# A change to a kernel

A Trainium2 kernel in raw Bass. Each change is traced through the code before it is run; then its result is given, and at the end why.

## The inputs

From the reference program:

~~~python
kernel_name = 'mk_adaln_d1_jaxref_r8_40161d'
_drawn_inputs = setup_inputs
def setup_inputs(seed: int=0):
    np.random.seed(seed)
    _w = jnp.asarray
    def _L0_attn_setup():
        import jax, jax.numpy as jnp
        import numpy as np
        B, L, E, H = (4, 128, 128, 16)
        D = E // H
        SPARSITY = 0.4
        NEG_INF = jnp.float32(-1e+30)
        key = jax.random.key(seed)
        ks = jax.random.split(key, 8)
        s = 0.02
        return {'hidden_states': jax.random.normal(ks[0], (B, L, E), jnp.float32), 'qkv_w': jax.random.normal(ks[1], (3 * E, E), jnp.float32) * s, 'qkv_b': jax.random.normal(ks[2], (3 * E,), jnp.float32) * s, 'r_w1': jax.random.normal(ks[3], (E // 4, E), jnp.float32) * s, 'r_b1': jax.random.normal(ks[4], (E // 4,), jnp.float32) * s, 'r_w2': jax.random.normal(ks[5], (H, E // 4), jnp.float32) * s, 'r_b2': jax.random.normal(ks[6], (H,), jnp.float32) * s}
    _L0_attn_in = _L0_attn_setup()
    def _L0_ffn_setup():
        import jax, jax.numpy as jnp
        import numpy as np
        B, T, D, E = (4, 128, 128, 8)
        HD = 4 * D
        key = jax.random.key(seed)
        k1, k2, k3, k4 = jax.random.split(key, 4)
        std = 0.5 * D ** (-0.5)
        bound = 3.0 ** 0.5 * std
        x = jax.random.normal(k1, (B, T, D), dtype=jnp.float32)
        router_w = jax.random.normal(k2, (E, D), dtype=jnp.float32) * 0.02
        expert_fc = jax.random.uniform(k3, (E, D, HD), dtype=jnp.float32, minval=-bound, maxval=bound)
        expert_proj = jax.random.normal(k4, (E, D, HD), dtype=jnp.float32) * 0.02
        return {'x': x, 'router_w': router_w, 'expert_fc': expert_fc, 'expert_proj': expert_proj}
    _L0_ffn_in = _L0_ffn_setup()
    _L0_c = _w((lambda *s: np.random.randn(*s).astype(np.float32) * 0.05)(1, 128))
    _L0_wmod = _w((lambda *s: np.random.randn(*s).astype(np.float32) * 0.05)(128, 6 * 128) * 128 ** (-0.5))
    _d = {'L0_attn_hidden_states': _L0_attn_in['hidden_states'], 'L0_attn_qkv_w': _L0_attn_in['qkv_w'], 'L0_attn_qkv_b': _L0_attn_in['qkv_b'], 'L0_attn_r_w1': _L0_attn_in['r_w1'], 'L0_attn_r_b1': _L0_attn_in['r_b1'], 'L0_attn_r_w2': _L0_attn_in['r_w2'], 'L0_attn_r_b2': _L0_attn_in['r_b2'], 'L0_ffn_router_w': _L0_ffn_in['router_w'], 'L0_ffn_expert_fc': _L0_ffn_in['expert_fc'], 'L0_ffn_expert_proj': _L0_ffn_in['expert_proj'], 'L0_c': _L0_c, 'L0_wmod': _L0_wmod}
    _x0 = _d['L0_attn_hidden_states']
    _d['L0_attn_hidden_states'] = jax.random.normal(jax.random.fold_in(jax.random.key(seed), 1), (1, 2048, 128), dtype=_x0.dtype)
    del _x0
    return _d
def setup_inputs(seed=0):
    import zlib
    import numpy as np
    out = dict(_drawn_inputs(seed))
    spreads = {}
    factors = {'L0_attn_qkv_w': 8.0,
     'L0_attn_qkv_b': 8.0,
     'L0_attn_r_w1': 8.0,
     'L0_attn_r_b1': 8.0,
     'L0_attn_r_w2': 8.0}
    for name, (base, spread) in spreads.items():
        noise = np.random.default_rng([zlib.crc32(name.encode()), seed]).standard_normal(out[name].shape)
        drawn = base * np.exp(spread * noise) if base else spread * noise
        out[name] = jnp.asarray(drawn.astype(out[name].dtype))
    for name, factor in factors.items():
        out[name] = (out[name] * factor).astype(out[name].dtype)
    return out
~~~

## The kernel

This version passes the check below. Parts that the changes do not touch are left out, as marked.

~~~python
import itertools
from contextlib import ExitStack
import concourse.bass as bass
from concourse import mybir
P = 128
F32 = mybir.dt.float32
BF16 = mybir.dt.bfloat16
FP16 = mybir.dt.float16
I32 = mybir.dt.int32
U32 = mybir.dt.uint32
ALU = mybir.AluOpType
ACT = mybir.ActivationFunctionType
AX = mybir.AxisListType
L = 2048
E = 128
H = 16
D = E // H
KEEP = int(L * 0.4)
NT = L // P
NP = H // 2
RH = E // 4
EPS = 1e-5
REM = KEEP - 6 * P
GAP = P - REM
BLOCKS = 7
SHARED = 3
STEPS = 13
EVEN_ORDER = [0, 1, 2, 4, 5, 6, 3]
ODD_ORDER = [3, 0, 1, 2, 4, 5, 6]
STEP_BLOCK = EVEN_ORDER + ODD_ORDER[1:]
NOT_KEPT = 1023.0
PARTS = 3
KROWS = 6 * D
SROWS = KROWS + PARTS
SUNITS = 64
TURNED = [4, 5, 6, 0, 1, 2]
STEP_COLUMN = [TURNED.index(x) for x in EVEN_ORDER[:6]] + [6] + [7 + TURNED.index(x) for x in ODD_ORDER[1:]]
SCORE_COLS = [[(3 * P, 6 * P + REM), (0, 3 * P)], [(10 * P, 13 * P), (6 * P + GAP, 10 * P)]]
LEAD = 46
UNITS = list(range(SUNITS))
for after, kind in ((60, "turn_k"), (54, "turn_m_even"), (22, "turn_m_odd"), (9, "index"), (5, "turn_o")):
    UNITS.insert(after + 1, kind)
RING = 3
NE = 8
HD = 4 * E
SLOT_TILES = NT + NE
assert len(UNITS) % RING == 0
ROUNDS = 11
CHUNKS = 8
CT = L // CHUNKS
def constants():
    import numpy as np
    p = np.arange(P)
    cols = {}
    cols["ident"] = np.eye(P)
    cols["same_head"] = (p[:, None] % H == p[None, :] % H)
    cols["before"] = (p[:, None] % H == p[None, :] % H) & (p[:, None] // H < p[None, :] // H)
    cols["place"] = np.broadcast_to(p, (P, P))
    u, js = np.arange(NT) // CHUNKS, np.arange(NT) % CHUNKS
    cols["token"] = (CT * js + P * u)[None, :] + p[:, None]
    cols["blocks"] = np.broadcast_to(EVEN_ORDER + ODD_ORDER, (P, 2 * BLOCKS))
    add = np.zeros((P, NP, STEPS))
    for i in range(NP):
        add[:, i, :6] = 2 * i
        add[:, i, 7:] = 2 * i + 1
        add[:, i, 6] = np.where(p < REM, 2 * i, np.where(p >= GAP, 2 * i + 1, 1 << 20))
    cols["row_add"] = add.reshape(P, -1)
    lo = np.where(p % H % 2 == 0, SHARED * P + REM, SHARED * P)
    cols["gap_from"] = lo[:, None]
    holds = ((p < REM) | (p >= GAP))
    cols["holds"] = holds[:, None]
    cols["lower"] = (p[:, None] < p[None, :])
    cols["expert"] = np.broadcast_to(np.repeat(np.arange(NE), NT) - NE, (P, NE * NT))
    cols["slot_tile"] = np.broadcast_to(np.repeat(np.arange(SLOT_TILES), NE), (P, SLOT_TILES * NE))
    st = np.zeros((ROUNDS + 1, 4))
    for r in range(ROUNDS):
        st[r] = np.arange(4) * (2.0 ** -4) * 4.0 ** -r
    cols["steps"] = np.broadcast_to(st.reshape(1, -1), (P, 4 * (ROUNDS + 1)))
    at, n = {}, 0
    for k, v in cols.items():
        at[k] = (n, n + v.shape[1])
        n += v.shape[1]
    table = np.concatenate([np.asarray(v, np.float32) for v in cols.values()], axis=1)
    return np.ascontiguousarray(table), at
def has(i, step):
    return not isinstance(i, int) or 0 <= i + step < NP
def product(engine, factor, i):
    return factor * i if isinstance(i, int) else engine.snap(factor * i)
def build(nc, x, w_q, w_kv, b_q, b_kv, w_r1, b_r1, w_r2, b_r2, c_col, wmod, w_route, w_fc, w_proj, const, out):
    _, at = constants()
    NCONST = const.shape[1]
    q_parts_dram = nc.dram_tensor("q_parts_dram", (H, PARTS, D, L), BF16, kind="Internal").ap()
    kv_dram = nc.dram_tensor("kv_dram", (L * H, 2 * D), F32, kind="Internal").ap()
    slots_dram = nc.dram_tensor("slots_dram", (SLOT_TILES * P, E), F32, kind="Internal").ap()
    y_dram = nc.dram_tensor("y_dram", (SLOT_TILES * P, E), F32, kind="Internal").ap()
    with ExitStack() as ctx:
        def sb(name, shape, dt=F32):
            return ctx.enter_context(nc.sbuf_tensor(name, shape, dt))
        def ps(name, shape, dt=F32):
            return ctx.enter_context(nc.psum_tensor(name, shape, dt))
        def sem(name):
            return ctx.enter_context(nc.semaphore(name))
        X = sb("X", [P, NT, E])
        C = sb("C", [P, NCONST])
        WQ = sb("WQ", [P, E])
        WKV = sb("WKV", [P, 2 * E])
        WR1 = sb("WR1", [P, RH])
        WR2 = sb("WR2", [P, 2, P])
        WMOD = sb("WMOD", [P, 6 * E])
        BQ = sb("BQ", [P, 1])
        BKV = sb("BKV", [1, 2 * E])
# ... lines 112 to 125 left out
        XN = sb("XN", [P, NT, E])
        HT = sb("HT", [P, SLOT_TILES * P])
        H1 = sb("H1", [P, 512])
        R0 = sb("R0", [P, CT])
        R = sb("R", [P, CT])
        QBUF = sb("QBUF", [P, 3 * L + PARTS * L // 2])
        QF = QBUF[:, 0:L]
        QR = QBUF[:, L:3 * L].rearrange("p (a l) -> p a l", a=2)
        QP = QBUF[:, 3 * L:].bitcast(BF16).rearrange("p (a l) -> p a l", a=PARTS)
        WE = QBUF[:, 0:NE * 2 * HD].rearrange("p (n c) -> p n c", n=NE)
        KV = sb("KV", [P, NT, 2 * E])
# ... lines 137 to 142 left out
        GT = sb("GT", [P, CT])
        EQ = sb("EQ", [P, CT])
# ... lines 145 to 150 left out
        ABUF = sb("ABUF", [P, 2 * L])
        rP = sb("rP", [P, NT])
        rA = sb("rA", [P, NT])
        BP = sb("BP", [P, 2, 2, NT * BLOCKS], FP16)
        apart = sb("apart", [P, NT, P], FP16)
        A1 = ABUF[:, :].bitcast(FP16).rearrange("p (b e t q) -> p b e t q", b=2, e=2, t=NT)
        B1 = sb("B1", [P, H, NT, BLOCKS], FP16)
        idx = sb("idx", [P, 2, STEPS], I32)
        G = sb("G", [P, 2, STEPS, 2 * D])
        KR = sb("KR", [P, 2, 2, STEPS, D])
        KS = sb("KS", [P, 2, STEPS, 64], BF16)
        RS = sb("RS", [P, 2, P], BF16)
        VS = sb("VS", [P, 2, STEPS, 32])
        KTM = sb("KTM", [P, 2, STEPS * P], BF16)
        KTE = sb("KTE", [P, 2, STEPS * P], BF16)
        QSM = sb("QSM", [P, 2, L], BF16)
        QSE = sb("QSE", [P, 2, L], BF16)
        identb = sb("identb", [P, P], BF16)
        MXU = sb("MXU", [P, 2, SUNITS])
        NM = sb("NM", [P, 3, 2 * NT])
        SM = sb("SM", [P, 2, PARTS, NT], BF16)
        MT = sb("MT", [PARTS * NT, 2, P], BF16)
        PR = sb("PR", [P, 2, L])
# ... lines 174 to 177 left out
        OS = sb("OS", [P, 512])
        REC = sb("REC", [P, 4, 4, 2])
        AT = sb("AT", [P, NT, E])
# ... lines 181 to 185 left out
        WROUTE = sb("WROUTE", [P, NE])
# ... lines 187 to 189 left out
        LM = sb("LM", [P, 4, NT])
        LE = KTM[:, 0, 0:2 * 6 * P].bitcast(F32).rearrange("p (a c) -> p a c", a=6)
        OH = sb("OH", [P, NE, NT])
        OHB = sb("OHB", [P, NE * NT], BF16)
        TOT = sb("TOT", [P, NE, NT])
        CUM = sb("CUM", [P, 1 + NE * NT])
        EN = sb("EN", [P, 6, NE])
        ENI = sb("ENI", [P, 2, NE], I32)
        SLB = sb("SLB", [P, NE, NT])
        SLC = sb("SLC", [P, NE, NT])
        slotF = sb("slotF", [P, NT])
        slot = sb("slot", [P, NT], I32)
        TE = KTM[:, 1, 0:2 * SLOT_TILES * NE].bitcast(F32).rearrange("p (s e) -> p s e", e=NE)
        TEF = sb("TEF", [P, SLOT_TILES])
        TEI = sb("TEI", [P, SLOT_TILES], I32)
# ... lines 205 to 207 left out
        WB = QSM[:, :, :].bitcast(F32)
        RELU = QSE[:, :, :].bitcast(F32)
        RL, R2 = RELU[:, 0, :].rearrange("p (a c) -> p a c", a=2), RELU[:, 1, :].rearrange("p (a c) -> p a c", a=2)
        WFC, WPROJ = WB[:, :, 0:HD], WB[:, :, HD:]
        YG = XN[:, :, :]
        HS = KV[:, :, :].rearrange("p t c -> p (t c)")[:, 0:SLOT_TILES * P].rearrange("p (t e) -> p t e", e=E)
        H2T = AT[:, :, :].rearrange("p t e -> p (t e)")
        YS = PR[:, :, :].rearrange("p a c -> p (a c)")[:, 0:SLOT_TILES * P].rearrange("p (t e) -> p t e", e=E)
        ST = ps("ST", [P, 2, 1024])
        SC = ps("SC", [P, RING, 512])
        OP = ps("OP", [P, 512])
        MI = SC[:, 2, :]
        def bank(pos):
            return SC[:, pos % RING, :]
        def bank16(pos):
            return SC[:, pos % RING, :].bitcast(BF16)
        def cc(name):
            a, b = at[name]
            return C[:, a:b]
        ident, same_head, before = cc("ident"), cc("same_head"), cc("before")
        token, blocks, row_add, steps = cc("token"), cc("blocks"), cc("row_add"), cc("steps")
# ... lines 229 to 344 left out
        LEAD_UNITS = list(range(36)) + ["turn_m_even"] + list(range(36, LEAD))
        KT1_POS = len(LEAD_UNITS) % RING
        @block.sync
        def _(sp):
# ... lines 349 to 362 left out
            def load_q(dst, i, par, loaded):
                for e in range(2):
                    src = q_parts_dram[bass.ds(2 * i + e, 1), :, :, :].rearrange("h a d l -> (h a d) l")
                    for row, n in ((0, 3), (3, 2), (5, 1)):
                        sp.dma_start(dst[64 * e + D * row:64 * e + D * (row + n), par, :],
                                     src[0:D * n, :]).then_inc(loaded, 16)
            def m_rows(i, par, e):
                sp.wait_ge([mt_even, mt_odd][e], i + 1)
                dst = QSE[64 * e + KROWS:64 * e + SROWS, par, :].rearrange("a (t q) -> a t q", q=P)
                sp.dma_start(dst, MT[:, e, :]).then_inc([mrow_even, mrow_odd][e], 16)
            def feed(i, b):
                if has(i, 1):
                    if has(i, -1):
                        sp.wait_ge(st_filled, 2 * STEPS * i)
                    load_q(QSE, i + 1, 1 - b, [qse_even, qse_odd][1 - b])
                m_rows(i, b, 1)
                if has(i, 2):
                    sp.wait_ge(s_filled, SUNITS * (i + 1))
                    load_q(QSM, i + 2, b, [qsm_even, qsm_odd][b])
                if has(i, 1):
                    m_rows(i + 1, 1 - b, 0)
# ... lines 384 to 387 left out
            feed(0, 0)
            with sp.Fori(1, NP - 4, 2) as i:
                feed(i, 1)
                feed(i + 1, 0)
            for i in range(NP - 3, NP):
                feed(i, i % 2)
            for n, w_part in enumerate((w_fc, w_proj)):
                sp.dma_start(WE[:, :, HD * n:HD * (n + 1)], w_part.rearrange("n p c -> p n c"))\
                    .then_inc(we_in, 16)
# ... lines 397 to 409 left out
        def _(pool):
# ... lines 411 to 439 left out
            def onehot(i, b):
                pool.wait_ge(idx_mm, i - 1)
                pool.wait_ge(prep_ready, i)
                pool.sem_inc(paced, 1)
                nc.gpsimd.tensor_copy(rP[:, :], rF[:, :, bass.ds(2 * i, 1)].rearrange("p t a -> p (t a)"))\
                    .then_inc(places_taken, 1)
                pool.wait_ge(places_taken, i - 1)
                pool.sem_inc(paced, 1)
                for t in range(NT):
                    last = nc.gpsimd.tensor_scalar(A1[:, b, 0, t, :], place16[:, :], rP[:, t:t + 1], None, ALU.is_equal)
                last.then_inc(onehot_ready, 1)
            def gathers(i, b):
                pool.wait_ge(idx_ready, i + 1)
                if has(i, -1):
                    pool.wait_ge(v_ready, i)
                    pool.sem_inc(paced, 1)
                for s in range(STEPS):
                    pool.indirect_dma_start(
                        G[:, b, s, :], None, kv_dram, bass.IndirectOffsetOnAxis(ap=idx[:, b, s:s + 1].bitcast(U32), axis=0),
                        bounds_check=L * H - 1, oob_is_err=False).then_inc(gathered, 16)
            def prep(i, b):
                pool.wait_ge(gathered, 16 * STEPS * (i + 1))
                pool.sem_inc(paced, 1)
                k = G[:, b, :, 0:D]
# ... lines 464 to 466 left out
                def rep(ap, n):
                    return ap.rearrange("p s (a d) -> p s a d", a=1).to_broadcast([P, STEPS, n, D])
                def stack(c, n):
                    return KS[:, b, :, D * c:D * (c + n)].rearrange("p s (a d) -> p s a d", a=n)
                nc.gpsimd.tensor_copy(stack(0, 3), rep(k, 3)).then_inc(k_step, 1)
                pool.wait_ge(k_step, 6 * i + 1)
# ... lines 473 to 490 left out
            def prep_v(i, b):
                pool.wait_ge(prep_ready, i + 1)
                if has(i, -2):
                    pool.wait_ge(pv_done, STEPS * (i - 1))
                    pool.sem_inc(paced, 1)
                nc.gpsimd.tensor_copy(VS[:, b, 0:6, 0:D], G[:, b, 0:6, D:2 * D]).then_inc(v_step, 1)
# ... lines 497 to 513 left out
            def prepare(i, b):
                gathers(i, b)
                prep(i, b)
                if has(i, 1):
                    onehot(i + 1, 1 - b)
                prep_v(i, b)
            with pool.Fori(2, NP - 3, 2) as i:
                prepare(i, 0)
                prepare(i + 1, 1)
            for i in range(NP - 2, NP):
                prepare(i, i % 2)
            pool.wait_ge(gate_ready, 1)
            pool.wait_ge(o_norm, 2 * NP)
            for g in range(4):
                nc.gpsimd.tensor_tensor(GAT[:, 4 * g:4 * g + 4, :], AT[:, 4 * g:4 * g + 4, :],
# ... lines 529 to 541 left out
        def _(act):
# ... lines 543 to 558 left out
            nc.scalar.activation(csig[:, :], ccol[:, :], ACT.Sigmoid).then_inc(silu_ready, 1)
            act.wait_ge(init_dve, 1)
            act.dma_start(slots_dram.rearrange("(t p) e -> p t e", p=P),
                          zeros[:, :].rearrange("p (a e) -> p a e", a=1).to_broadcast([P, SLOT_TILES, E]))\
               .then_inc(slots_zero, 16)
            for g in range(4):
                act.wait_ge(stats_ready, 8 * g + 8)
                nc.scalar.activation(std[:, 4 * g:4 * g + 4], mv[:, 4 * g:4 * g + 4, 1], ACT.Sqrt,
                                     bias=eps[:, 0:1]).then_inc(std_ready, 1)
            act.wait_ge(mod_ready, 2)
            for g in range(4):
                act.wait_ge(xt_done, g + 1)
                nc.scalar.activation(HT[:, 512 * g:512 * g + 512], ST[:, g // 2, 512 * (g % 2):512 * (g % 2) + 512],
                                     ACT.Identity, bias=mod_col[:, 0:1], scale=one_ca[:, 0:1])\
                    .then_inc(ht_ready, 1)
            act.wait_ge(h1_done, 1)
            nc.scalar.activation(H1[:, :], SC[:, 0, :], ACT.Relu, bias=BR1[:, 0:1]).then_inc(h1_ready, 1)
            act.wait_ge(logit_done, 1)
            nc.scalar.activation(R0[:, :], SC[:, 1, 0:CT], ACT.Sigmoid, bias=BR2[:, 0:1]).then_inc(score0, 1)
            act.wait_ge(score0, 1)
            nc.scalar.activation(junk[:, :], R0[:, :], ACT.Sigmoid).then_inc(score0, 1)
            for g in range(4):
                act.wait_ge(q_done, g + 1)
                src = ST[:, g // 2, 512 * (g % 2):512 * (g % 2) + 512]
                nc.scalar.activation(QF[:, 512 * g:512 * g + 512], src, ACT.Identity, bias=BQ[:, 0:1])\
                    .then_inc(q_ready, 1)
                nc.scalar.activation(QP[:, 0, 512 * g:512 * g + 512], src, ACT.Identity, bias=BQ[:, 0:1])\
                    .then_inc(q_ready, 1)
            for n in range(NT // 2):
                act.wait_ge(kv_done, n + 1)
                nc.scalar.activation(KV[:, 2 * n:2 * n + 2, :].rearrange("p t c -> p (t c)"),
                                     [OP[:, :], MI][n % 2], ACT.Copy).then_inc(kv_ready, 1)
            act.wait_ge(qpart_p, 1)
            nc.scalar.activation(QP[:, 1, :], QR[:, 0, :], ACT.Copy).then_inc(qpart_a, 1)
            act.wait_ge(qpart_p, 2)
            nc.scalar.activation(QP[:, 2, :], QR[:, 1, :], ACT.Copy).then_inc(qpart_a, 1)
            def copy_kt(i, b, pos):
                act.wait_ge(ktr_done, i + 1)
                nc.scalar.activation(KTM[64:128, b, 6 * P:13 * P], bank16(pos)[64:128, 0:7 * P], ACT.Copy)\
                    .then_inc(kt_odd, 1)
            def copy_o(i):
                act.wait_ge(pv_done, STEPS * (i + 1))
                if has(i, -1):
                    act.wait_ge(otr_done, i)
                nc.scalar.activation(OS[:, :], OP[:, :], ACT.Copy).then_inc(o_copied, 1)
            KT_STEP = UNITS.index("turn_k") * STEPS // len(UNITS)
            copy_kt(0, 0, 2)
            copy_kt(1, 1, KT1_POS)
            def take_columns(i, b):
                if has(i, -3):
                    act.wait_ge(onehot_odd, i - 2)
                act.wait_ge(idx_mm, i - 1)
                nc.scalar.activation(rA[:, :], rF[:, :, bass.ds(2 * i + 1, 1)].rearrange("p t a -> p (t a)"), ACT.Copy)\
                    .then_inc(rA_ready, 1)
                nc.scalar.activation(BP[:, b, :, :], B1[:, bass.ds(2 * i, 2), :, :].rearrange("p e t c -> p e (t c)"),
                                     ACT.Copy).then_inc(bp_ready, 1)
                act.wait_ge(rA_ready, i - 1)
            def distances(i, b, t):
                nc.scalar.activation(apart[:, t, :], place16[:, :], ACT.Abs, scale=-1.0,
                                     bias=rA[:, t:t + 1]).then_inc(apart_ready, 1)
            def onehot_of_distances(i, b):
                act.wait_ge(apart_ready, NT * (i - 1))
                act.wait_ge(idx_mm, i - 1)
                nc.scalar.activation(A1[:, b, 1, :, :], apart[:, :, :], ACT.Relu, scale=-1.0, bias=ones[:, 0:1])\
                    .then_inc(onehot_odd, 1)
            act.wait_ge(onehot_ready, 4)
            take_columns(2, 0)
            for t in range(NT):
                distances(2, 0, t)
            onehot_of_distances(2, 0)
            def weights(i, b):
                steps_before, halves_before = product(act, STEPS, i), product(act, 2 * STEPS, i)
                for s in range(STEPS):
                    for half in range(2):
                        act.wait_ge(st_filled, halves_before + 2 * s + half + 1)
                        if has(i, -1) or s >= 2:
                            act.wait_ge(pv_done, steps_before + s - 1)
                        nc.scalar.activation(PR[:, (b + s) % 2, 1024 * half:1024 * half + 1024], ST[:, half, :], ACT.Exp,
                                             scale=float(D) ** -0.5).then_inc(exp_done, 1)
                    if s == 0 and has(i, -1):
                        copy_o(i - 1)
                    if has(i, 3):
                        if s == 0:
                            take_columns(i + 3, 1 - b)
                        if 1 <= s <= NT // 2:
                            distances(i + 3, 1 - b, 2 * s - 2)
                            distances(i + 3, 1 - b, 2 * s - 1)
                        if s == NT // 2 + 1:
                            onehot_of_distances(i + 3, 1 - b)
                    if s == KT_STEP and has(i, 2):
                        copy_kt(i + 2, b, UNITS.index("turn_k"))
            weights(0, 0)
            with act.Fori(1, NP - 4, 2) as i:
                weights(i, 1)
                weights(i + 1, 0)
            for i in range(NP - 3, NP):
                weights(i, i % 2)
            copy_o(NP - 1)
            def turned2(g):
                act.wait_ge(xt2_done, g + 1)
                nc.scalar.activation(H2T[:, 512 * g:512 * g + 512], ST[:, g // 2, 512 * (g % 2):512 * (g % 2) + 512],
                                     ACT.Identity, bias=mod_col[:, 3:4], scale=one_cb[:, 0:1])\
                    .then_inc(h2_ready, 1)
# ... lines 662 to 676 left out
            def relu(n, b):
                act.wait_ge(up_done, n + 1)
                if not isinstance(n, int) or n >= 2:
                    act.wait_ge(sq_done, n - 1)
                nc.scalar.activation(RL[:, b, :], SC[:, b, :], ACT.Relu).then_inc(relu_done, 1)
            def y_out_of_psum(n, b):
                act.wait_ge(down_done, n + 1)
                nc.scalar.activation(YS[:, bass.ds(n, 1), :].rearrange("p a e -> p (a e)"), ST[:, b, 0:E], ACT.Copy)\
                    .then_inc(y_ready, 1)
# ... lines 686 to 693 left out
            y_out_of_psum(SLOT_TILES - 1, 1)
        @block.vector
        def _(dve):
            v = nc.vector
            dve.wait_ge(const_in, 16)
            next_step = itertools.count(1).__next__
# ... lines 700 to 733 left out
            dve.wait_ge(dve_step, next_step())
            v.tensor_scalar(gneg[:, :, :].rearrange(g2), g_ps, -1.0, 0.25, ALU.mult, ALU.max).then_inc(dve_step, 1)
            dve.wait_ge(dve_step, next_step())
            v.tensor_tensor(gabs[:, :, :].rearrange(g2), g_ps, gneg[:, :, :].rearrange(g2), ALU.max)\
                .then_inc(dve_step, 1)
            dve.wait_ge(dve_step, next_step())
# ... lines 740 to 754 left out
            dve.wait_ge(score0, 2)
            v.tensor_scalar(R[:, :], junk[:, :], 0.5, None, ALU.max).then_inc(dve_step, 1)
            dve.wait_ge(dve_step, next_step())
            v.tensor_scalar(cand[:, 0, :], steps[:, 0:4], 0.5, None, ALU.add).then_inc(dve_step, 1)
# ... lines 759 to 774 left out
            T = cand[:, ROUNDS, 0:1]
# ... lines 776 to 818 left out
            v.tensor_copy(aF[:, :, :].rearrange("p t h -> p (t h)"), aI[:, :]).then_inc(pos_ready, 1)
            def index(i, b, pos):
                dve.wait_ge(idx_mm, i + 1)
                if has(i, -2):
                    dve.wait_ge(gathered, 16 * STEPS * (i - 1))
                v.scalar_tensor_tensor(idx[:, b, :], bank(pos)[:, 0:STEPS], float(H),
                                       row_add[:, bass.ds(STEPS * i, STEPS)],
                                       ALU.mult, ALU.add).then_inc(idx_ready, 1)
            def maximum(b, u, pos, units_before):
                e, half = u // 32, u % 2
                a, z = SCORE_COLS[e][half]
                dve.wait_ge(s_filled, units_before + u + 1)
                v.tensor_reduce(MXU[:, b, u:u + 1], bank(pos)[:, 0:z - a], AX.X, ALU.max)\
                    .then_inc(s_reduced, 1)
            def split_max(i, b, e):
                k = 5 * (2 * i + e)
                dve.wait_ge(s_reduced, SUNITS * i + 32 * (e + 1))
                v.tensor_reduce(NM[:, 0, 0:NT], MXU[:, b, 32 * e:32 * e + 32].rearrange("p (n two) -> p n two", two=2),
                                AX.X, ALU.max, negate=True).then_inc(m_chain, 1)
                dve.wait_ge(m_chain, k + 1)
                if has(i, -1):
# ... lines 840 to 847 left out
            def copy_mt(i, e, pos):
                dve.wait_ge([mtr_even, mtr_odd][e], i + 1)
                if has(i, -1):
                    dve.wait_ge([mrow_even, mrow_odd][e], 16 * i)
                v.tensor_copy(MT[:, e, :], bank16(pos)[0:PARTS * NT, 0:P]).then_inc([mt_even, mt_odd][e], 1)
            def copy_kt(i, b, pos):
                dve.wait_ge(ktr_done, i + 1)
                v.tensor_copy(KTM[0:64, b, 0:7 * P], bank16(pos)[0:64, 0:7 * P]).then_inc(kt_even, 1)
            def copy_kte(i, b):
                dve.wait_ge(kt_odd, i + 1)
                dve.wait_ge(kt_even, i + 1)
                if has(i, -2):
                    dve.wait_ge(st_filled, 2 * STEPS * (i - 1))
                v.tensor_copy(KTE[:, b, :], KTM[:, b, :]).then_inc(kte_ready, 1)
            def normalize(i, pos):
                dve.wait_ge(otr_done, i + 1)
                t = bank(pos).rearrange("p (b g c) -> p b g c", b=4, g=4)
                if has(i, -1):
                    dve.wait_ge(o_norm, 2 * i)
                v.reciprocal(REC[:, :, :, :], t[:, :, :, D::16]).then_inc(rec_ready, 1)
                dve.wait_ge(rec_ready, i + 1)
                for e in range(2):
                    dst = AT[:, :, bass.ds(2 * D * i + D * e, D)].rearrange("p (g b) d -> p b g d", g=4)
                    v.tensor_tensor(dst, t[:, :, :, 16 * e:16 * e + D],
                                    REC[:, :, :, e:e + 1].to_broadcast([P, 4, 4, D]), ALU.mult)\
                        .then_inc(o_norm, 1)
            def onehot(i, b):
                for e in range(2):
                    for t in range(NT):
                        last = v.tensor_scalar(A1[:, b, e, t, :], place16[:, :], rF[:, t, 2 * i + e:2 * i + e + 1],
                                               None, ALU.is_equal)
                last.then_inc(onehot_ready, 1)
            def columns(h0, h1):
                for h in range(h0, h1):
                    e = h % 2
                    v.tensor_tensor(B0[:, h, :, :], aF[:, :, h:h + 1].to_broadcast([P, NT, BLOCKS]),
                                    blocks[:, BLOCKS * e:BLOCKS * (e + 1)].rearrange("p (a n) -> p a n", a=1)
                                    .to_broadcast([P, NT, BLOCKS]), ALU.is_equal).then_inc(b_parts, 1)
                dve.wait_ge(b_parts, h1)
                last = v.tensor_tensor(B1[:, h0:h1, :, :], B0[:, h0:h1, :, :],
                                       token.rearrange("p (a t b) -> p a t b", a=1, b=1)
                                       .to_broadcast([P, h1 - h0, NT, BLOCKS]), ALU.mult)
                last.then_inc(onehot_ready, 1)
            dve.wait_ge(pos_ready, 3)
            columns(0, 2)
            onehot(0, 0)
            index(0, 0, 0)
            onehot(1, 1)
            columns(2, H)
            index(1, 1, 1)
            copy_kt(0, 0, 2)
            copy_kte(0, 0)
            for n, kind in enumerate(LEAD_UNITS):
                if kind == "turn_m_even":
                    copy_mt(0, 0, n)
                else:
                    if kind == 32:
                        split_max(0, 0, 0)
                    maximum(0, kind, n, 0)
            copy_kt(1, 1, KT1_POS)
            def pair(i, b):
                units = product(dve, SUNITS, i)
                last_pair = not has(i, 1)
                for pos, kind in enumerate(UNITS):
                    if kind == "turn_o":
                        if has(i, -1):
                            normalize(i - 1, pos)
                    elif kind == "index":
                        if has(i, 2):
                            index(i + 2, b, pos)
                    elif kind == "turn_m_odd":
                        copy_mt(i, 1, pos)
                        if not last_pair:
                            copy_kte(i + 1, 1 - b)
                    elif kind == "turn_m_even":
                        if not last_pair:
                            copy_mt(i + 1, 0, pos)
                    elif kind == "turn_k":
                        if has(i, 2):
                            copy_kt(i + 2, b, pos)
                    else:
                        u = LEAD + kind
                        if u < SUNITS:
                            maximum(b, u, pos, units)
                            if u == SUNITS - 1:
                                split_max(i, b, 1)
                        elif not last_pair:
                            maximum(1 - b, u - SUNITS, pos, units + SUNITS)
                            if u - SUNITS == 31:
                                split_max(i + 1, 1 - b, 0)
# ... lines 938 to 945 left out
            def residual_and_stats(g):
                dve.wait_ge(gated, g + 1)
                v.tensor_tensor(X2[:, 4 * g:4 * g + 4, :], GAT[:, 4 * g:4 * g + 4, :], X[:, 4 * g:4 * g + 4, :],
                                ALU.add).then_inc(x2_ready, 1)
                dve.wait_ge(x2_ready, g + 1)
                for t in range(4 * g, 4 * g + 4):
                    v.bn_stats(stats[:, t, :], X2[:, t, :]).then_inc(stats2_ready, 1)
                for t in range(4 * g, 4 * g + 4):
                    dve.wait_ge(stats2_ready, 8 * g + t - 4 * g + 1)
                    v.bn_aggr(mv[:, t, :], stats[:, t, :]).then_inc(stats2_ready, 1)
            def normalize2(g):
                dve.wait_ge(std2_ready, g + 1)
                v.reciprocal(rstd[:, 4 * g:4 * g + 4], std[:, 4 * g:4 * g + 4]).then_inc(tail_step, 1)
                dve.wait_ge(tail_step, next_tail())
                for t in range(4 * g, 4 * g + 4):
                    v.tensor_scalar(XN2[:, t, :], X2[:, t, :], mv[:, t, 0:1], rstd[:, t:t + 1], ALU.subtract,
                                    ALU.mult).then_inc(xn2_ready, 1)
# ... lines 963 to 968 left out
            def te(ap):
                return ap.rearrange("p (t e) -> p t e", e=NE)
            def bc(ap):
                return ap.rearrange("p (t a) -> p t a", a=1).to_broadcast([P, NT, NE])
            LG = OP[:, 0:NT * NE]
            v.tensor_reduce(LM[:, 0, :], te(LG), AX.X, ALU.max).then_inc(tail_dve, 1)
            dve.wait_ge(tail_dve, 1)
            v.tensor_tensor(te(LE[:, 0, :]), te(LG), bc(LM[:, 0, :]), ALU.subtract).then_inc(tail_dve, 1)
# ... lines 977 to 982 left out
            dve.wait_ge(tail_step, next_tail())
            v.tensor_reduce(LM[:, 3, :], te(LE[:, 2, :]), AX.X, ALU.max).then_inc(tail_step, 1)
            dve.wait_ge(tail_step, next_tail())
            v.tensor_tensor(te(LE[:, 3, :]), te(LE[:, 2, :]), bc(LM[:, 3, :]), ALU.is_equal).then_inc(tail_step, 1)
# ... lines 987 to 997 left out
            RANK = OP[:, 0:P]
# ... lines 999 to 1044 left out
            def expert_of(n):
                return dve.value_load(TEI[0:1, bass.ds(n, 1)], min_val=0, max_val=NE - 1)
            def take_fc(n, b, e):
                if not isinstance(n, int) or n >= 2:
                    dve.wait_ge(up_done, n - 1)
                v.tensor_copy(WFC[:, b, :], WE[:, bass.ds(e, 1), 0:HD].rearrange("p a c -> p (a c)"))\
                    .then_inc(fc_ready, 1)
            def take_proj(n, b, e):
                if not isinstance(n, int) or n >= 2:
                    dve.wait_ge(down_done, n - 1)
                v.tensor_copy(WPROJ[:, b, :], WE[:, bass.ds(e, 1), HD:].rearrange("p a c -> p (a c)"))\
                    .then_inc(proj_ready, 1)
            def square(n, b):
                dve.wait_ge(relu_done, n + 1)
                if not isinstance(n, int) or n >= 2:
                    dve.wait_ge(down_done, n - 1)
                v.tensor_tensor(R2[:, b, :], RL[:, b, :], RL[:, b, :], ALU.mult).then_inc(sq_done, 1)
# ... lines 1062 to 1073 left out
            for g in range(4):
# ... lines 1075 to 1079 left out
                v.tensor_tensor(GAT[:, t4, :], H2T.rearrange("p (t e) -> p t e", e=E)[:, t4, :], X2[:, t4, :],
                                ALU.add).then_inc(out_ready, 1)
        @block.tensor
        def _(pe):
            mm = nc.tensor.matmul
            pe.wait_ge(const_in, 16)
            pe.wait_ge(silu_ready, 2)
# ... lines 1087 to 1092 left out
            for g in range(4):
                for t in range(4 * g, 4 * g + 4):
                    pe.wait_ge(xn_ready, t + 1)
                    last = nc.tensor.transpose(ST[:, g // 2, 512 * (g % 2) + P * (t % 4):512 * (g % 2) + P * (t % 4) + P],
                                               XN[:, t, :], ident)
                last.then_inc(xt_done, 1)
# ... lines 1099 to 1110 left out
            def kv(n):
                if n >= 2:
                    pe.wait_ge(kv_ready, n - 1)
                to = [OP[:, :], MI][n % 2]
                for t in range(2):
                    o = to[:, 2 * E * t:2 * E * t + 2 * E]
                    mm(o, ones[0:1, :], BKV[0:1, :], start=True, stop=False)
                    last = mm(o, HT[:, P * (2 * n + t):P * (2 * n + t) + P], WKV[:, :], start=False, stop=True)
                last.then_inc(kv_done, 1)
# ... lines 1120 to 1130 left out
            for u in range(2):
                last = nc.tensor.transpose(MI[:, P * u:P * u + P], W5[:, P * u:P * u + P], ident)
            last.then_inc(pos_done, 1)
            def index_mm(i, b, pos):
                pe.wait_ge(onehot_ready, i + 3 if has(i, -1) else 2)
                if has(i, -2):
                    pe.wait_ge(onehot_odd, i - 1)
                    pe.wait_ge(bp_ready, i - 1)
                for e in range(2):
                    for t in range(NT):
                        cols = BP[:, b, e, BLOCKS * t:BLOCKS * (t + 1)] if has(i, -2) else B1[:, 2 * i + e, t, :]
                        last = mm(bank(pos)[:, 6 * e:6 * e + BLOCKS], A1[:, b, e, t, :], cols,
                                  start=(e == 0 and t == 0), stop=(e == 1 and t == NT - 1), skip_group_check=True)
                last.then_inc(idx_mm, 1)
            def turn_k(i, b, pos):
                pe.wait_ge(prep_ready, i + 1)
                pe.sem_inc(turning, 1)
                for s in range(STEPS):
                    col = STEP_COLUMN[s]
                    if s <= 6:
                        o = bank16(pos)[0:64, P * col:P * col + P]
                        last = nc.tensor.transpose(o, RS[:, b, 0:64] if s == 6 else KS[:, b, s, :], identb[:, :])
                    if s >= 6:
                        o = bank16(pos)[64:128, P * (col - 6):P * (col - 6) + P]
                        last = nc.tensor.transpose(o, RS[:, b, 64:128] if s == 6 else KS[:, b, s, :], identb[:, :])
                last.then_inc(ktr_done, 1)
            def turn_m(i, e, pos):
                pe.wait_ge([m_split_even, m_split_odd][e], i + 1)
                pe.sem_inc(turning, 1)
                nc.tensor.transpose(bank16(pos)[0:PARTS * NT, 0:P], SM[:, e, :, :].rearrange("p a t -> p (a t)"),
                                    identb[:, :]).then_inc([mtr_even, mtr_odd][e], 1)
            def turn_o(i, pos):
                pe.wait_ge(o_copied, i + 1)
                for q in range(4):
                    last = nc.tensor.transpose(bank(pos)[:, P * q:P * q + P], OS[:, P * q:P * q + P], ident)
                last.then_inc(otr_done, 1)
            def score_tile(i, b, u, pos):
                e, qt, half = u // 32, u % 32 // 2, u % 2
                a, z = SCORE_COLS[e][half]
                mm(bank(pos)[:, 0:z - a], QSM[:, b, P * qt:P * qt + P], KTM[:, b, a:z],
                   start=True, stop=True).then_inc(s_filled, 1)
            def free_bank(i, pos, units):
                while True:
                    pos -= RING
                    if pos < 0:
                        i, pos, units = i - 1, pos + len(UNITS), units - SUNITS
                    kind = UNITS[pos]
                    if isinstance(i, int) and i < 0:
                        pe.wait_ge(s_reduced, LEAD - len(UNITS) + pos + 1)
                    elif done(i, kind) or (kind == "turn_o" and not has(i, -1)):
                        continue
                    elif kind == "turn_o":
                        pe.wait_ge(o_norm, 2 * i)
                    elif kind == "index":
                        pe.wait_ge(idx_ready, i + 3)
                    elif kind == "turn_k":
                        pe.wait_ge(kt_odd, i + 3)
                        pe.wait_ge(kt_even, i + 3)
                    elif kind == "turn_m_odd":
                        pe.wait_ge(mt_odd, i + 1)
                    elif kind == "turn_m_even":
                        pe.wait_ge(mt_even, i + 2)
                    else:
                        pe.wait_ge(s_reduced, units + LEAD + kind + 1)
                    return
            def scores(i, b, s, c, halves_before):
                half = c // 2
                n = halves_before + 2 * s + half
                if (has(i, -1) or s >= 1) and c % 2 == 0:
                    pe.wait_ge(exp_done, n - 1)
                col = STEP_COLUMN[s]
                rows = 64 + KROWS if s < 6 else P
                last = mm(ST[:, half, 512 * (c % 2):512 * (c % 2) + 512], KTE[0:rows, b, P * col:P * col + P],
                          QSE[0:rows, b, 512 * c:512 * c + 512], start=True, stop=True)
                if c % 2:
                    last.then_inc(st_filled, 1)
            def weigh_v(i, b, s, halves_before):
                pe.wait_ge(exp_done, halves_before + 2 * s + 2)
                if s == 0:
                    pe.wait_ge(v_ready, i + 1)
                    if has(i, -1):
                        pe.wait_ge(o_copied, i)
                for g in range(4):
                    last = mm(OP[32 * g:32 * g + 32, :], VS[:, b, s, :], PR[:, (b + s) % 2, 512 * g:512 * g + 512],
                              start=(s == 0), stop=(s == STEPS - 1))
                last.then_inc(pv_done, 1)
            def done(i, kind):
                if kind in ("index", "turn_k"):
                    return not has(i, 2)
                if kind == "turn_m_odd" or kind == "turn_o":
                    return False
                return not has(i, 1) and (kind == "turn_m_even" or LEAD + kind >= SUNITS)
            def unit(i, b, pos, units):
                kind = UNITS[pos]
                last_pair = not has(i, 1)
                if done(i, kind):
                    return
                free_bank(i, pos, units)
                if kind == "turn_o":
                    if has(i, -1):
                        turn_o(i - 1, pos)
                elif kind == "index":
                    if has(i, 2):
                        index_mm(i + 2, b, pos)
                elif kind == "turn_k":
                    if has(i, 2):
                        turn_k(i + 2, b, pos)
                elif kind == "turn_m_odd":
                    turn_m(i, 1, pos)
                elif kind == "turn_m_even":
                    if not last_pair:
                        turn_m(i + 1, 0, pos)
                else:
                    u = LEAD + kind
                    if u < SUNITS:
                        score_tile(i, b, u, pos)
                    elif not last_pair:
                        if u == SUNITS:
                            pe.wait_ge([qsm_even, qsm_odd][1 - b], 48 * (i + b) + 96)
                            pe.wait_ge(kt_odd, i + 2)
                            pe.wait_ge(kt_even, i + 2)
                        score_tile(i + 1, 1 - b, u - SUNITS, pos)
            index_mm(0, 0, 0)
            pe.wait_ge(pos_ready, 3)
            index_mm(1, 1, 1)
            turn_k(0, 0, 2)
            pe.wait_ge(kt_odd, 1)
            pe.wait_ge(kt_even, 1)
            pe.wait_ge(idx_ready, 2)
            pe.wait_ge(qsm_even, 16 * 6)
            for n, kind in enumerate(LEAD_UNITS):
                if n >= RING:
                    before_it = LEAD_UNITS[n - RING]
                    if before_it == "turn_m_even":
                        pe.wait_ge(mt_even, 1)
                    else:
                        pe.wait_ge(s_reduced, before_it + 1)
                if kind == "turn_m_even":
                    turn_m(0, 0, n)
                else:
                    score_tile(0, 0, kind, n)
            pe.wait_ge(s_reduced, LEAD)
            turn_k(1, 1, KT1_POS)
            pe.wait_ge(kt_odd, 2)
            pe.wait_ge(kt_even, 2)
            def pair(i, b):
                units, halves_before = product(pe, SUNITS, i), product(pe, 2 * STEPS, i)
                pe.wait_ge(kte_ready, i + 1)
                pe.wait_ge([qse_even, qse_odd][b], 48 * (i - b) + 96)
                pe.wait_ge(mrow_even, 16 * (i + 1))
                if not has(i, -1):
                    pe.wait_ge(init_dve, 1)
                at_unit = 0
                for s in range(STEPS):
                    if s == 6:
                        pe.wait_ge(mrow_odd, 16 * (i + 1))
                    pieces = [("scores", c) for c in range(4)] + ([("weigh", s - 1)] if s else [])
                    upto = len(UNITS) * (s + 1) // STEPS
                    n_units = upto - at_unit
                    for n, (piece, arg) in enumerate(pieces):
                        if piece == "scores":
                            scores(i, b, s, arg, halves_before)
                        else:
                            weigh_v(i, b, arg, halves_before)
                        stop = upto if n == len(pieces) - 1 else at_unit + 1
                        while at_unit < stop:
                            unit(i, b, at_unit, units)
                            at_unit += 1
                weigh_v(i, b, STEPS - 1, halves_before)
            pair(0, 0)
            with pe.Fori(1, NP - 4, 2) as i:
                pair(i, 1)
                pair(i + 1, 0)
            for i in range(NP - 3, NP):
                pair(i, i % 2)
            pe.wait_ge(s_reduced, SUNITS * NP)
            pe.wait_ge(o_norm, 2 * (NP - 1))
            pe.wait_ge(mt_odd, NP)
            turn_o(NP - 1, 0)
            for g in range(4):
                for t in range(4 * g, 4 * g + 4):
                    pe.wait_ge(xn2_ready, t + 1)
                    c0 = 512 * (g % 2) + P * (t % 4)
                    last = nc.tensor.transpose(ST[:, g // 2, c0:c0 + P], XN2[:, t, :], ident)
                last.then_inc(xt2_done, 1)
            for t in range(NT):
                pe.wait_ge(h2_ready, t // 4 + 1)
                last = mm(OP[:, NE * t:NE * t + NE], H2T[:, P * t:P * t + P], WROUTE[:, :], start=True, stop=True)
            last.then_inc(route_done, 1)
            pe.wait_ge(oh_ready, 1)
            mm(OP[:, 0:P], lowerb[:, :], OHB[:, :], start=True, stop=True)
            mm(OP[:, P:2 * P], onesb[:, :], OHB[:, :], start=True, stop=True).then_inc(rank_done, 1)
            pe.wait_ge(slots_in, 16)
            for q in range((SLOT_TILES + 3) // 4):
                if q >= 2:
                    pe.wait_ge(hst_ready, q - 1)
                for t in range(4 * q, min(4 * q + 4, SLOT_TILES)):
                    c0 = P * (t % 4)
                    last = nc.tensor.transpose(ST[:, q % 2, c0:c0 + P], HS[:, t, :], ident)
                last.then_inc(hst_done, 1)
            pe.wait_ge(hst_ready, (SLOT_TILES + 3) // 4)
            def up(n, b):
                pe.wait_ge(fc_ready, n + 1)
                if not isinstance(n, int) or n >= 2:
                    pe.wait_ge(relu_done, n - 1)
                for c in range(4):
                    last = mm(SC[:, b, P * c:P * c + P], WFC[:, b, P * c:P * c + P], HT[:, bass.ds(n * P, P)],
                              start=True, stop=True)
                last.then_inc(up_done, 1)
            def down(n, b):
                pe.wait_ge(proj_ready, n + 1)
                pe.wait_ge(sq_done, n + 1)
                if not isinstance(n, int) or n >= 2:
                    pe.wait_ge(y_ready, n - 1)
                for c in range(4):
                    last = mm(ST[:, b, 0:E], R2[:, b, P * c:P * c + P], WPROJ[:, b, P * c:P * c + P],
                              start=(c == 0), stop=(c == 3))
                last.then_inc(down_done, 1)
            pe.wait_ge(o_norm, 2 * NP)
            up(0, 0)
            up(1, 1)
# ... lines 1352 to 1358 left out
def kernel(**inputs):
# ... lines 1360 to 1366 left out
    arrays = {
# ... lines 1368 to 1373 left out
        "b_r1": np.tile(g["L0_attn_r_b1"], 4).reshape(P, 1),
        "w_r2": g["L0_attn_r_w2"].T,
        "b_r2": np.tile(g["L0_attn_r_b2"], CHUNKS).reshape(P, 1),
# ... lines 1377 to 1386 left out
    args = [nc.dram_tensor(k, a.shape, mybir.dt.from_np(a.dtype), kind="ExternalInput").ap() for k, a in arrays.items()]
    args.append(nc.dram_tensor("out_0", (1, L, E), F32, kind="ExternalOutput").ap())
    build(nc, *args)
    r = run_bass_kernel_spmd(nc, [arrays], core_ids=[0])
    return r.results[0]["out_0"]
~~~

## The check

Each version is built for the chip and then run in the instruction-level simulator with its race detector on. The run must end, and the outputs must be finite and agree with the reference within bounds. A version can fail by a data race, a semaphore race, a deadlock, NaN or inf, wrong values, a read of memory that it has not written, or a refusal by the build. The simulator fills memory that was never written with NaN and refuses most reads of bytes that still belong to an earlier tile.

## Change 1, to the kernel above

~~~diff
--- before.py
+++ after.py
@@ -41,6 +41,34 @@
 for after, kind in ((60, "turn_k"), (54, "turn_m_even"), (22, "turn_m_odd"), (9, "index"), (5, "turn_o")):
     UNITS.insert(after + 1, kind)
 RING = 3
+TENSOR_COST = {"turn_o": 0.45, "index": 0.9, "turn_k": 0.8, "turn_m_odd": 0.1, "turn_m_even": 0.1, "scores": 0.22,
+               "weigh": 0.95}
+VECTOR_COST = {"turn_o": 1.3, "index": 0.3, "turn_k": 0.7, "turn_m_odd": 1.0, "turn_m_even": 0.3}
+SCORE_COST = (0.17, 0.5)
+SPLIT_COST = 1.3
+HANDOVER = 0.2
+def order_of_pair():
+    pieces = [(s, x) for s in range(STEPS) for x in [0, 1, 2, 3] + (["weigh"] if s else [])]
+    order, unit, now, vector, read = [], 0, 0.0, 0.0, []
+    while pieces or unit < len(UNITS):
+        free = read[unit - RING] + HANDOVER if unit >= RING else 0.0
+        share = len(UNITS) * (1 - len(pieces) / (5 * STEPS - 1))
+        if unit < len(UNITS) and (not pieces or (now >= free and unit < share + AHEAD)):
+            kind = UNITS[unit]
+            tensor, vec = (TENSOR_COST[kind], VECTOR_COST[kind]) if isinstance(kind, str) else SCORE_COST
+            if kind in (SUNITS - 1 - LEAD, SUNITS + 31 - LEAD):
+                vec += SPLIT_COST
+            now = max(now, free) + tensor
+            vector = max(vector, now + HANDOVER) + vec
+            read.append(vector)
+            order.append(("unit", unit))
+            unit += 1
+        else:
+            s, x = pieces.pop(0)
+            now += TENSOR_COST["weigh" if x == "weigh" else "scores"]
+            order.append((s, x))
+    return order
+AHEAD = 2
 NE = 8
 HD = 4 * E
 SLOT_TILES = NT + NE
@@ -1280,22 +1308,16 @@
                 pe.wait_ge(mrow_even, 16 * (i + 1))
                 if not has(i, -1):
                     pe.wait_ge(init_dve, 1)
-                at_unit = 0
-                for s in range(STEPS):
-                    if s == 6:
+                for s, x in order_of_pair():
+                    if s == "unit":
+                        unit(i, b, x, units)
+                        continue
+                    if (s, x) == (6, 0):
                         pe.wait_ge(mrow_odd, 16 * (i + 1))
-                    pieces = [("scores", c) for c in range(4)] + ([("weigh", s - 1)] if s else [])
-                    upto = len(UNITS) * (s + 1) // STEPS
-                    n_units = upto - at_unit
-                    for n, (piece, arg) in enumerate(pieces):
-                        if piece == "scores":
-                            scores(i, b, s, arg, halves_before)
-                        else:
-                            weigh_v(i, b, arg, halves_before)
-                        stop = upto if n == len(pieces) - 1 else at_unit + 1
-                        while at_unit < stop:
-                            unit(i, b, at_unit, units)
-                            at_unit += 1
+                    if x == "weigh":
+                        weigh_v(i, b, s - 1, halves_before)
+                    else:
+                        scores(i, b, s, x, halves_before)
                 weigh_v(i, b, STEPS - 1, halves_before)
             pair(0, 0)
             with pe.Fori(1, NP - 4, 2) as i:
~~~

### Trace

1. Hunks in order.
   - Hunk 1 adds cost tables, `HANDOVER`, `order_of_pair()` and `AHEAD = 2`. This is Python only, with no buffer or semaphore.
   - Hunk 2, in the tensor engine's `pair`, replaces the fixed interleave of pieces and units with that order. It moves the issue position of `unit`, `scores` and `weigh_v` relative to each other. SC, ST, OP and the semaphores are used as before, and the `mrow_odd` wait moves to `(s, x) == (6, 0)`.

2. Does the generator build? There are 13·4 + 12 = 64 pieces, which equals `5 * STEPS - 1`. The first branch holds whenever `not pieces` and units remain, so `pop(0)` never meets an empty list. Each string kind has a key in both tables, and `AHEAD` is bound before `build` runs. Inside `pair`, `unit` is still the nested function. `weigh_v(i, b, s - 1, ...)` receives 0..11, and step 12 follows the loop. Units come out as 0..68 and pieces in the old order; only the merge differs.

3. Positions: kinds 0–5 sit at 0–5, `turn_o` at 6, `index` at 11, kind 17 at 19, kind 18 at 20, `turn_m_odd` at 25, kind 49 at 52, `turn_m_even` at 58 and `turn_k` at 65. With d pieces done, a unit u is allowed early only if u < 69d/64 + 2 and the modelled clock has reached `read[u-3] + 0.2`.

4. Is `turn_o` ever ahead of step 0's scores? It waits `o_copied, i + 1` with its argument i-1, hence i. That comes from `copy_o(i - 1)`, which the scalar engine issues after both step 0 exponentials, so all four step 0 scores must precede it. Unit 6 needs 69d/64 > 4, so d ≥ 4, and d = 4 is exactly (0,0)..(0,3). The modelled run places it after d = 8. The copy's other waits, `pv_done` 13i and `otr_done` i-1, belong to earlier pairs. This closes.

5. Is `turn_m_odd` late for step 6? Piece (6,0) waits `mrow_odd, 16 * (i + 1)`. That increment needs `m_rows(i, b, 1)`, which waits `mt_odd`, which waits `mtr_odd`, which needs unit 25. If unit 25 came after (6,0), the tensor engine would wait on itself. The old code had 31 units issued by then, so the new order has to be run by hand.
   - Start: units 0, 1 (now .34), (0,0) at .56, unit 2 at .73 with read2 = 1.87. Unit 3 comes after d = 3 (1.34, read 2.37), unit 4 after d = 5 (1.95, 2.87), unit 5 after d = 6 (2.34, 3.37).
   - d = 8 at 2.78; `turn_o` to 3.23, read 4.73; unit 7 at 3.40, read 5.23. Weigh 0 gives d = 9 at 4.35; unit 8 at 4.52, read 5.73.
   - Unit 9 after d = 11 (5.13, 6.23), unit 10 after d = 13 (5.74, 6.73), weigh 1 to 6.69. `index` to 7.59, read 8.09; unit 12 at 7.76 (8.59), unit 13 at 7.93 (9.09).
   - Unit 14 after d = 16 (8.54, 9.59), unit 15 after d = 18 (9.15, 10.09). Weigh 2 to 10.10; units 16, 17, 18 end at 10.61 with reads 10.59, 11.09, 11.59.
   - Unit 19 after d = 20 (11.00), with the split cost read 13.39. Unit 20 after d = 22 (11.61, 13.89), unit 21 after d = 23 (12.00, 14.39).
   - Unit 22 needs 13.59: weigh 3 at 12.95, then (5,0), (5,1), (5,2) to 13.61, and unit 22 at 13.78, read 14.89.
   - Unit 23 needs 14.09: (5,3) gives 14.00, then weigh 4 gives d = 29 at 14.95.
   - Unit 23 at 15.12 and unit 24 (free 14.59) at 15.29. Unit 25 is free at 14.89 + 0.2 = 15.09, so it is issued at once.
   Only then does (6,0) follow. The margin is 0.2 of model time, but the order is fixed when the kernel is built, so real timing cannot undo it.

6. Can the chain of step 5 stall elsewhere? `split_max(i, b, 1)` follows unit 19. The vector engine then works through units 20–24, all issued, before `copy_mt(i, 1, pos)`, whose `mrow_odd, 16 * i` is from the prior pair. On the sync queue, `m_rows(i, b, 1)` stands behind only `load_q(QSE, ...)`, which waits `st_filled` 26i. It stands ahead of the `s_filled, SUNITS * (i + 1)` wait. No later tensor instruction is needed. Part of `split_max` is left out; its order against units is unchanged.

7. Can the end of a pair lock? `KT_STEP` is 65·13 // 69 = 12, so the scalar engine's `copy_kt(i + 2, ...)` follows the step 12 exponentials. Unit 68 reuses the bank of unit 65, and `free_bank` waits `kt_odd, i + 3`. Unit 68 must therefore follow (12,3). The share rule alone would allow it at d = 62, with (12,2) and (12,3) as the question.

8. Correction to step 7: `weigh` ends each step, so at d = 62 the two remaining are (12,3) and weigh 11. The risk is still real by share alone, and time decides. While pieces remain the model never idles, so now ≤ 22.84 + 13.23 = 36.07. The vector work through unit 65 is 38.2 − 1.5 = 36.7, starting no earlier than .37, so read65 ≥ 37.07. Unit 68 therefore cannot precede a piece. `turn_k` itself needs only Pool's `prep_ready`, whose unit-side source is `index` at 11 (part of `prep` is left out).

9. Remaining waits from pieces or units.
   - `index_mm(i + 2)` needs `onehot_ready` i+5 from Pool's `prepare(i + 1)`, whose printed waits include `idx_mm` i+1, gathers of pair i+1 and `pv_done` of earlier pairs. `onehot_odd` and `bp_ready` come from the previous pair or the lead.
   - Unit 20 waits QSM and KTM data of pair i+1; `feed(i-1)` needs `s_filled` 64i, already met.
   - `copy_kte(i + 1)` waits `st_filled` 26i, also earlier.
   - `turn_m_even` at 58 follows split kind 49 at 52.
   Apart from (6,0), treated in step 5, no piece depends on these later units within its own pair.

10. Can the new merge race? Each ring reuse is preceded by `free_bank`, and the unit sequence is unchanged. ST reuse keeps `exp_done, n - 1`. PR reuse keeps the `pv_done` wait in the scalar engine. OP keeps the `o_copied` wait at s = 0. KTM[b] is overwritten only after `ktr_done`; the reading scores ended at unit 19, and the Trainium skill's tensor engine page says matmuls complete in program order. In QSE, steps below 6 use 112 rows, while the odd maximum rows are 112–114, so the arriving DMA does not overlap them; (6,0) and later come after the wait. Different groups occupy different banks, so by the Trainium skill's PSUM page one start flag does not clear another group's bits.

11. Do the last pairs break? At i = 7 the skipped kinds return from `done` before `free_bank`, and `free_bank` passes over them with `continue`. Unit 25 still precedes (6,0). At i = 6, `index` and `turn_k` are absent, and so are the scalar and vector copies, both guarded by `has(i, 2)`. At i = 0 the `turn_o` slot waits but issues nothing, and its vector counterpart issues nothing either. The loop keeps per-pair counts identical: 69 unit slots, 52 scores, 13 weighs.

12. Forecast: a pass. The riskiest item is the `mrow_odd` wait before (6,0), closed because units 23–25 are issued after weigh 4, at 15.29 against a release at 15.09. The second is unit 68, closed by 36.07 < 37.27. Neither depends on run-time speed. Residual doubt lies in the omitted Pool and split lines.

Verdict before the run: it passes the check (chance of passing: 88 in 100).

### Result

The version deadlocked.

~~~text
DeadlockException: Deadlock detected!
simulate(): machine quiescent with 6 timeline(s) still parked — deadlock:
  Core 0: DVE waits for PE, PE waits for SP, SP waits for DVE.
  The program has branches, so an instruction said to be still to come may never run.
  Core 0: DVE is stuck at I-2515 (TensorCopy, kernel.py:880): mtr_odd (Sem164) is 0 and must be >= 1. PE I-4552 (Matmult, kernel.py:1188) would add 1, but comes 5 instructions after I-4544, where PE is stuck; 5 more instructions would add to it.
  Core 0: PE is stuck at I-4544 (EventSemaphore, just before kernel.py:1231): mrow_odd (Sem168) is 0 and must be >= 16. SP I-97 (DMACopy, kernel.py:400) would add 16, but SP is stuck at it; 5 more instructions would add to it.
  Core 0: SP is stuck at I-97 (DMACopy, kernel.py:400): mt_odd (Sem166) is 0 and must be >= 1. DVE I-2515 (TensorCopy, kernel.py:880) would add 1, but DVE is stuck at it; 5 more instructions would add to it.
  Core 0: PL is stuck at I-587 (EventSemaphore, just before kernel.py:524): pv_done (Sem171) is 5 and must be >= 13. PE I-4558 (Matmult, kernel.py:1242) would add 1, but comes 10 instructions after I-4544, where PE is stuck; 72 more instructions would add to it.
  Core 0: ACT is stuck at I-1181 (EventSemaphore, just before kernel.py:664): st_filled (Sem169) is 12 and must be >= 13. PE I-4546 (Matmult, kernel.py:1231) would add 1, but comes 2 instructions after I-4544, where PE is stuck; 143 more instructions would add to it.
~~~

## Trying a fix

PE waits before (6,0) for `mrow_odd` 16; SP's row copy waits for `mt_odd`, and DVE's `copy_mt` waits for `mtr_odd` 1, which PE's own later `turn_m` adds. In `order_of_pair`, unit 16 ends at 10.27, so `vector = max(vector, now + HANDOVER) + vec` starts from 10.47, giving read 10.97, against 10.59 in trace step 5. Reads 19 and 22 become 13.77 and 15.65. Unit 25 is then free at 15.85, but unit 24 ends at 15.29: (6,0), (6,1) and (6,2) reach 15.95 first, five instructions past the wait. The change's test `now >= free and unit < share + AHEAD` knows costs, not this dependence. A repair must force `turn_m_odd` before (6,0). The generator is the place, since the wait protects the rows step 6 reads.

~~~diff
--- before.py
+++ after.py
@@ -54,5 +54,6 @@
         free = read[unit - RING] + HANDOVER if unit >= RING else 0.0
         share = len(UNITS) * (1 - len(pieces) / (5 * STEPS - 1))
-        if unit < len(UNITS) and (not pieces or (now >= free and unit < share + AHEAD)):
+        due = bool(pieces) and pieces[0] == (6, 0) and unit <= UNITS.index("turn_m_odd")
+        if unit < len(UNITS) and (not pieces or due or (now >= free and unit < share + AHEAD)):
             kind = UNITS[unit]
             tensor, vec = (TENSOR_COST[kind], VECTOR_COST[kind]) if isinstance(kind, str) else SCORE_COST
~~~

With (6,0) next, every unit through 25 is now issued first, whatever the costs. Only unit 25 moves before it, as in the old order, and its inputs need nothing from step 6. The model gains 0.56 idle, so its clock while pieces remain is at most 36.63, below unit 68's release of at least 37.27; the tail therefore still closes. Unit order and waits stay. A fault hidden in later pairs or left-out Pool lines is the remaining doubt. Chance of passing: 91 in 100.

The patched version passed the check.

The run confirms that issuing unit 25 before (6,0) frees the cycle and that the rest of the reordered schedule passes the check; the patched version was not run on a chip. The patch cures the fault with one rule that ignores the costs. It gives up filling the modelled idle time before unit 25 with (6,0) to (6,2). Inserting `turn_m_odd` earlier in `UNITS` is another place, but would rest on the costs again.

## Why change 1 failed

The deciding rule comes from the code: the producer at the head of a chain must be issued before its own engine's wait on the end of that chain. In the old loop `upto` was 31 after step 5, so unit 25 came first whatever the costs. A chip would hang too (not run), since the wait is unsatisfiable.

The trace in hindsight. Step 5 asked the right question and miscounted. "units 16, 17, 18 end at 10.61 with reads 10.59, 11.09, 11.59" adds 0.5 to the old 10.09 and assumes the vector engine was still busy. With the idle branch, the reads are 10.97, 11.47 and 11.97.

The error carries on. Unit 19 follows (4,2), not (4,0). Unit 20 misses its release by 0.01 (11.66 against 11.67) and follows weigh 3. Unit 22 follows weigh 4, where the vector clock idles again.

Step 11's "Unit 25 still precedes (6,0)" and step 12's "15.29 against a release at 15.09" fall with it. A claimed margin of 0.2 after dozens of sums called for a second count; all constants were printed. Step 8's bound for unit 68 holds: 36.07 against at least 37.27. Step 10's "Different groups occupy different banks" is too broad, though its conclusion stands: the four groups of `weigh_v` share the one bank of OP and are kept apart by their 32-partition quadrants.

To carry over. When a build-time cost model replaces a fixed interleave, recompute its order exactly, including each idle branch of `max`, and check that every unit feeding a wait on the same engine is emitted before that wait.
